# A change to a kernel

A Trainium2 kernel in raw Bass. Each change is traced through the code before it is run; then its result is given, and at the end why.

## The inputs

From the reference program:

~~~python
kernel_name = 'mk_audio_tower_d4_tok_aud1d256_r4_574c9d'
~~~

The reference program's inputs, by name, type and shape:

~~~text
x: float32 [64, 4000]
L0_attn_Wq: float32 [64, 64]
L0_attn_bq: float32 [64]
L0_attn_Wk: float32 [64, 64]
L0_attn_bk: float32 [64]
L0_attn_Wv: float32 [64, 64]
L0_attn_bv: float32 [64]
L0_attn_Wo: float32 [64, 64]
L0_attn_bo: float32 [64]
L0_ffn_Wr: float32 [64, 8]
L0_ffn_br: float32 [8]
L0_ffn_W1: float32 [8, 64, 128]
L0_ffn_b1: float32 [8, 128]
L0_ffn_W2: float32 [8, 128, 64]
L0_ffn_b2: float32 [8, 64]
L0_ffn_gamma: float32 [64]
L0_ffn_beta: float32 [64]
L1_attn_W_Q: float32 [64, 64]
L1_attn_W_K: float32 [64, 64]
L1_attn_W_V: float32 [64, 64]
L1_ffn_ln1_w: float32 [64]
L1_ffn_ln2_w: float32 [64]
L1_ffn_wq: float32 [64, 64]
L1_ffn_wk: float32 [32, 64]
L1_ffn_wv: float32 [32, 64]
L1_ffn_wo: float32 [64, 64]
L1_ffn_router_w: float32 [8, 64]
L1_ffn_w1: float32 [8, 170, 64]
L1_ffn_w2: float32 [8, 64, 170]
L1_ffn_w3: float32 [8, 170, 64]
L2_attn_W_embed: float32 [3, 192, 64]
L2_attn_b_embed: float32 [3, 192]
L2_attn_W_out: float32 [64, 192]
L2_attn_b_out: float32 [64]
L2_ffn_attention_mask: float32 [8, 1, 1, 1024]
L2_ffn_wr: float32 [64, 1]
L2_ffn_br: float32 [1]
L2_ffn_w1: float32 [64, 256]
L2_ffn_b1: float32 [256]
L2_ffn_w2: float32 [256, 64]
L2_ffn_b2: float32 [64]
L3_attn_Wqkv: float32 [64, 1536]
L3_attn_Wout: float32 [512, 64]
L3_attn_bout: float32 [64]
L3_ffn_gate_w: float32 [64, 8]
L3_ffn_gate_b: float32 [8]
L3_ffn_w1: float32 [8, 64, 256]
L3_ffn_b1: float32 [8, 256]
L3_ffn_w2: float32 [8, 256, 64]
L3_ffn_b2: float32 [8, 64]
~~~

## The kernel

This version passes the check below. Parts that the changes do not touch are left out, as marked.

~~~python
import itertools
import math
from contextlib import ExitStack
import numpy as np
import concourse.bass as bass
from concourse import mybir
F32 = mybir.dt.float32
BF16 = mybir.dt.bfloat16
ALU = mybir.AluOpType
ACT = mybir.ActivationFunctionType
AX = mybir.AxisListType
BATCH, SAMPLES = 64, 4000
C = 64
POINTS = 4 * (SAMPLES - 1) + 1
T = (POINTS - 64) // 64 + 1
PT = 125
OFF = T - PT
ROWS = (OFF, PT)
# ... lines 19 to 21 left out
BODIES = 4
TRANSPOSED = ("L2_attn_W_out",)
PER = {
    "att3.const_loaded": 5,
    "att3.yT_ready": 2,
    "att3.qk_ready": 5,
    "att3.qk_done": 5,
# ... lines 29 to 33 left out
    "att0.max_ready": 4,
# ... lines 35 to 44 left out
    "att1.max_ready": 4,
# ... lines 46 to 57 left out
    "att3.exp_ready": 16,
    "att3.kept": 2,
    "att3.loaded": 2,
# ... lines 61 to 68 stand in the diff
    "att3.scaled": 16,
    "att3.stored": 2,
    "att3.v0_ready": 2,
    "att3.v1_ready": 2,
    "att3.v_done": 2,
# ... lines 74 to 93 left out
    "ret1.qk_ready": 2,
# ... lines 95 to 139 left out
class Event:
# ... lines 141 to 148 left out
    def one(self):
        self.fired += 1
        return self.sem, self.unit
    def after(self, i, k=None):
        k = self.per - 1 if k is None else k
        return self.sem, (i * self.per + (self.per + k + 2)) * self.unit
    def before(self, i):
        return self.sem, (i * self.per + (self.per + 1)) * self.unit
    def lagging(self, i):
        return self.sem, (i * self.per + 1) * self.unit
    def latest(self, i):
        return self.after(i, (self.fired - 1) % self.per)
# ... lines 161 to 166 left out
    def one(self, u):
        self.fired += 1
        return self.sems[u], 16
    def after(self, n, u):
        return self.sems[u], (n - u) * (8 * self.per) + 16 * self.per + self.start
# ... lines 172 to 176 left out
        self.before, self.used = pr.last.events if pr.last else {}, []
# ... lines 178 to 206 left out
    def psum(self, name, shape, dt=F32):
        return self.ctx.enter_context(self.nc.psum_tensor(f"{self.name}_{name}", shape, dt))
# ... lines 209 to 237 left out
class Norm:
    def __init__(self, st, rows, groups, bodies=1, name="norm"):
# ... lines 240 to 250 left out
    def center(self, v, i, x, chain):
        v.reduce_sum(self.sum[:, :], x, AX.X).then_inc(*chain.one())
        v.wait_ge(*chain.latest(i))
        v.tensor_scalar(self.sum[:, :], self.sum[:, :], -1.0 / C, None, ALU.mult).then_inc(*chain.one())
        v.wait_ge(*chain.latest(i))
        v.tensor_tensor(self.xc[:, :, :], x, bc(self.sum[:, :], C), ALU.add).then_inc(*self.centered.one())
    def scale(self, v, i, k, x, out, eps, chain):
        v.wait_ge(*self.squared.after(i, k))
        v.reduce_sum(self.var[:, :], self.sq[:, :, :], AX.X).then_inc(*chain.one())
        v.wait_ge(*chain.latest(i))
# ... lines 261 to 475 left out
def pipelined(engine, front, main, steps=None):
# ... lines 477 to 485 left out
    def __init__(self, st, bodies, name="norm", rows=PT, groups=4, ways=1, about=True):
# ... lines 487 to 536 left out
def waves(engine, parts, steps, period=2):
# ... lines 538 to 553 left out
def since(n, first):
    return not isinstance(n, int) or n >= first
# ... lines 556 to 593 left out
class Rank:
# ... lines 595 to 599 left out
        self.earlier = st.sb("rank_earlier", [rows, EXPERTS * EXPERTS])
    def select(self, v, i, w, sel, chain):
# ... lines 602 to 605 left out
        v.wait_ge(*chain.latest(i))
# ... lines 607 to 609 left out
        v.wait_ge(*chain.latest(i))
        v.tensor_tensor(self.gt[:, :, :, :], self.gt[:, :, :, :], self.eq[:, :, :, :], ALU.add).then_inc(
            *chain.one())
        v.wait_ge(*chain.latest(i))
        v.reduce_sum(self.rank[:, :, :], self.gt[:, :, :, :], AX.X).then_inc(*chain.one())
        v.wait_ge(*chain.latest(i))
        return v.tensor_scalar(sel, self.rank[:, :, :], float(self.k), None, ALU.is_lt)
def stage_attention0(pr, A, h, mean_dram):
    H, D = 4, 16
    DV = D + 1
    ROOM = 128 // H
    STEPS, PERIOD = 8, 4
    WAVES, ROUNDS = 12, 8
    with Stage(pr, "att0") as st:
# ... lines 624 to 628 left out
        H1 = st.sb("H1", [PT, 2, 2, 2, C])
        ident = st.sb("ident", [128, 128])
# ... lines 631 to 638 left out
        xT = st.sb("xT", [2 * C, 2, T])
# ... lines 640 to 642 left out
        V = st.sb("V", [PT, 2, 2, 2 * H, 32])
# ... lines 644 to 664 left out
        block, before = pr.block, st.before
# ... lines 666 to 692 left out
        pX = st.psum("pX", [128, 512])
        pQ = st.psum("pQ", [128, 2, 512])
        pS = st.psum("pS", [PT, 4, 512])
        pO = st.psum("pO", [128, 512])
# ... lines 697 to 729 left out
        def _(pe):
# ... lines 731 to 775 left out
            def front(n, u, step):
                beside = since(n, 1)
                if step % 2 == 0:
# ... lines 779 to 781 left out
                    pe.wait_ge(*max_ready.after(n, d - 1))
# ... lines 783 to 795 left out
                if step == 3:
                    pe.wait_ge(*max_ready.after(n, 1))
                    st.held(pe)
                    turn_max(n, 0)
                if step == 7:
# ... lines 801 to 805 left out
                    ins.then_inc(*v_done.one())
            def main(n, u, step):
                if step == 1:
                    pe.wait_ge(*max_ready.after(n))
# ... lines 810 to 877 left out
        def _(a):
# ... lines 879 to 884 left out
            def proj(n, u, step):
                if step == 5:
                    a.wait_ge(*qk_done.after(n))
                    a.activation(qT[:, u % 2, :, :], pQ[:, :, 0:T], ACT.Identity, bias=bqk[:, 0:1])
                    a.activation(kT[:, u, :, :], pQ[:, :, T:2 * T], ACT.Identity, bias=bqk[:, 1:2]).then_inc(
# ... lines 890 to 900 left out
            def post(n, u, step):
                if step == 1:
                    a.wait_ge(*o_done.after(n))
                    a.activation(OT[:, :, :].rearrange("p b t -> p (b t)"), pO[:, 0:2 * T], ACT.Copy).then_inc(
                        *OT_ready.one())
                if step == 5:
                    a.wait_ge(*back.after(n))
                    a.activation(oT[:, :], pX[:, 0:T], ACT.Copy).then_inc(*oT_ready.one())
# ... lines 909 to 915 left out
        def _(v):
# ... lines 917 to 925 left out
            def add_max(n, u, b):
                v.wait_ge(*m_done.after(n, b))
                v.tensor_tensor(qmT[:, b, :], pQ[:, b, 0:T], qT[:, u % 2, b, :], ALU.add).then_inc(*qm_ready.one())
# ... lines 929 to 934 left out
            def proj(n, u, step):
                if step == 3:
                    v.wait_ge(*xT_done.after(n))
                    v.tensor_scalar(xT[:, u % 2, :], pO[:, 0:T], -10000.0, 10000.0, ALU.max, ALU.min).then_inc(
                        *xT_ready.one())
            def front(n, u, step):
                if step == 7:
                    v.wait_ge(*v_done.after(n))
# ... lines 943 to 946 left out
                if step % 2 == 0:
# ... lines 948 to 955 left out
                    ins.then_inc(*max_ready.one())
# ... lines 957 to 995 left out
def stage_router0(pr, A, mean_dram, extra, gates, chosen):
    capacity = float(math.ceil(BATCH * T * 1.25 / EXPERTS))
    E, B, F = EXPERTS, BATCH, 128
    with Stage(pr, "route") as st:
        mT = st.sb("mean", [C + 1, B])
        wr = st.sb("wr", [C + 1, E])
        ident = st.sb("ident", [128, 128])
# ... lines 1003 to 1032 left out
        block, before = pr.block, st.before
# ... lines 1034 to 1085 left out
        def _(v):
            v.wait_ge(*st.begun())
            st.held(v)
            def link(ins):
                ins.then_inc(*vec.one())
                v.wait_ge(*vec.latest(0))
            def softmax(k, src, dst, sig):
# ... lines 1093 to 1100 left out
                v.wait_ge(*sig.latest(0))
# ... lines 1102 to 1138 left out
def stage_ffn0(pr, A, h, extra, gates, chosen):
    E, F = EXPERTS, 128
    STEPS, PERIOD, WAVES = 4, 8, 16
    with Stage(pr, "ffn0") as st:
# ... lines 1143 to 1145 left out
        H1 = st.sb("H1", [PT, 2, 2, 2, C])
        ident = st.sb("ident", [128, 128])
# ... lines 1148 to 1152 left out
        xT = st.sb("xT", [2 * C, T])
# ... lines 1154 to 1161 left out
        scaled = st.sb("scaled", [PT, 4, C])
# ... lines 1163 to 1175 left out
        block, before = pr.block, st.before
# ... lines 1177 to 1215 left out
        pX = st.psum("pX", [128, 512])
# ... lines 1217 to 1414 left out
LOW = T + PT
def stage_retention1(pr, A, h):
    STEPS, WAVES, ROUNDS = 4, 6, 8
    with Stage(pr, "ret1") as st:
# ... lines 1419 to 1422 left out
        H1 = st.sb("H1", [PT, 2, 2, 2, C])
        ident = st.sb("ident", [128, 128])
# ... lines 1425 to 1427 left out
        xT = st.sb("xT", [2 * C, T])
        turn = st.sb("turn", [2 * C, 2, 2, T])
        qkT = st.sb("qkT", [2 * C, 2, T])
        V = st.sb("V", [PT, 2, 2, 2, C])
        P = st.sb("P", [PT, 2, LOW])
# ... lines 1433 to 1442 left out
        block, before = pr.block, st.before
# ... lines 1444 to 1471 left out
        pX = st.psum("pX", [128, 512])
        pR = st.psum("pR", [128, 2, 512])
        pV = st.psum("pV", [PT, 512])
        pS = st.psum("pS", [PT, 2, 512])
        pO = st.psum("pO", [PT, 512])
# ... lines 1477 to 1618 left out
def stage_attention1(pr, A, h, hx_dram, flatT_dram, mix_dram):
    H, D, KV = 4, 16, 2
# ... lines 1621 to 1623 left out
    STEPS, PERIOD, WAVES = 8, 4, 12
    with Stage(pr, "att1") as st:
# ... lines 1626 to 1631 left out
        H1 = st.sb("H1", [PT, 2, 2, 2, C])
        ident = st.sb("ident", [128, 128])
# ... lines 1634 to 1643 left out
        xT = st.sb("xT", [2 * C, 2, T])
        turn = st.sb("turn", [128, 2, 2, 2, T])
# ... lines 1646 to 1648 left out
        V = st.sb("V", [PT, PERIOD, 2, 2 * KV, 32])
# ... lines 1650 to 1684 left out
        block, before = pr.block, st.before
# ... lines 1686 to 1730 left out
        pX = st.psum("pX", [128, 512])
        pQ = st.psum("pQ", [128, 2, 512])
        pS = st.psum("pS", [PT, 4, 512])
        pO = st.psum("pO", [128, 512])
# ... lines 1735 to 1997 left out
        def _(a):
# ... lines 1999 to 2001 left out
            def pre(n, u, step):
                if step == 3:
                    norm.square_scalar(a, n)
                if step == 7:
                    a.wait_ge(*xT_done.after(n))
                    a.activation(xT[:, u % 2, :], pO[:, 0:T], ACT.Copy, scale=ln[:, 0:1]).then_inc(*xT_ready.one())
            def front(n, u, step):
                if step == 0:
                    a.wait_ge(*v_done.after(n))
                    a.activation(V[:, u, :, :, 0:D].rearrange("p t g d -> p (t g) d"),
                                 pQ[0:PT, 0, 0:4 * KV * D].rearrange("p (g d) -> p g d", d=D),
                                 ACT.Copy).then_inc(*v_ready.one())
# ... lines 2014 to 2020 left out
            def post(n, u, step):
                if step == 1:
                    a.wait_ge(*o_done.after(n))
                    a.activation(OT[:, :, :].rearrange("p b t -> p (b t)"), pO[:, 0:2 * T], ACT.Copy).then_inc(
                        *OT_ready.one())
                if step == 5:
                    a.wait_ge(*back.after(n))
                    a.activation(oT[:, :], pX[:, 0:T], ACT.Copy).then_inc(*oT_ready.one())
            def ends(n, u, step):
# ... lines 2030 to 2032 left out
                if step == 5:
# ... lines 2034 to 2036 left out
                    a.activation(flT[:, u % 2, :], pO[:, 0:T], ACT.Copy, scale=ln[:, 1:2]).then_inc(
# ... lines 2038 to 2042 left out
            def mixed(n, u, step):
                if step == 3:
# ... lines 2045 to 2047 left out
                    a.activation(mixT[:, u % 2, :], pO[0:2 * E, 0:T], ACT.Copy).then_inc(*mixT_ready.one())
            waves(a, (pre, nothing, front, main, post, ends, last, mixed), STEPS, PERIOD)
        @block.vector
        def _(v):
# ... lines 2052 to 2054 left out
            v.memset(V[:, :, :, :, :], 0.0).then_inc(*memset_done.one())
# ... lines 2056 to 2062 left out
            v.memset(V[:, :, :, :, D:DV], 1.0).then_inc(*memset_done.one())
            v.wait_ge(*memset_done.after(0))
            def add_max(n, u, b):
                v.wait_ge(*m_done.after(n, b))
                v.tensor_tensor(qmT[:, b, :], pQ[:, b, 0:T], qT[:, u % 2, b, :], ALU.add).then_inc(*qm_ready.one())
# ... lines 2068 to 2091 left out
            def front(n, u, step):
                if step % 2 == 0:
# ... lines 2094 to 2099 left out
                    v.tensor_reduce(M[:, 1, b, hd:hd + 2, D], pS[:, 2:4, 0:T], AX.X, ALU.max,
                                    negate=True).then_inc(*max_ready.one())
# ... lines 2102 to 2132 left out
            def mixed(n, u, step):
                def link(ins):
                    ins.then_inc(*vec.one())
                    v.wait_ge(*vec.latest(n))
# ... lines 2137 to 2167 left out
def split_weights(v, w, rest, hm, mh, lh, chain):
    top, low = slice(0, C), slice(C, 2 * C)
    def link(ins):
        ins.then_inc(*chain.one())
        v.wait_ge(*chain.latest(0))
# ... lines 2173 to 2180 left out
class Thirds:
    def __init__(self, st, name, columns):
        self.st = st
# ... lines 2184 to 2188 left out
    def split(self, e, n, u, x):
# ... lines 2190 to 2192 left out
        def link(ins):
            ins.then_inc(*self.chain.one())
            e.wait_ge(*self.chain.latest(n))
# ... lines 2196 to 2208 left out
def stage_experts1(pr, A, h, hx_dram, flatT_dram, mix_dram):
    E, NCH = EXPERTS, 12
    with Stage(pr, "moe1") as st:
# ... lines 2212 to 2217 left out
        ident = st.sb("ident", [128, 128])
        X = st.sb("X", [PT, 2, 2, 2, C])
        H1 = st.sb("H1", [PT, 2, 2, 2, C])
# ... lines 2221 to 2232 left out
        yT_ready = st.event("yT_ready", bodies=BODIES)
        turned = st.event("turned", bodies=BODIES)
        h_ready = st.event("h_ready", bodies=BODIES)
        block, before = pr.block, st.before
# ... lines 2237 to 2301 left out
        def _(pe):
# ... lines 2303 to 2329 left out
            def main(n, u, ahead):
                def outputs(first):
                    if first == 0:
                        pe.wait_ge(*yT_ready.before(n))
# ... lines 2334 to 2341 left out
                for step in range(NCH):
# ... lines 2343 to 2347 left out
                    if step == 9:
                        pe.wait_ge(*yT_ready.after(n))
# ... lines 2350 to 2357 left out
        def _(a):
# ... lines 2359 to 2363 left out
            def main(n, u, ahead):
                for step in range(NCH):
                    ahead(step)
                    if step == 6:
                        a.wait_ge(*y_done.after(n))
                        a.activation(yT[:, :], pY[:, 0:T], ACT.Copy).then_inc(*yT_ready.one())
# ... lines 2370 to 2396 left out
def stage_attention2(pr, A, h):
    TH, HEADS, W = T // 3, 3, 192
    WC = W // 2
    SCALE = C ** -0.5
    STEPS, PERIOD, WAVES, ROUNDS = 5, 6, 14, 8
    GR = 2 * HEADS
    EVEN = TH // 16 * 16
    with Stage(pr, "att2") as st:
# ... lines 2405 to 2407 left out
        H1 = st.sb("H1", [TH, 2, HEADS, 2, C])
        ident = st.sb("ident", [128, 128])
# ... lines 2410 to 2417 left out
        xT = st.sb("xT", [2 * C, 2, T])
        AT = st.sb("AT", [2 * C, 2, HEADS, TH])
        V = st.sb("V", [TH, 2, 2, HEADS * C])
        nb = st.sb("nb", [TH, GR])
        P = st.sb("P", [TH, 2, GR, TH])
        den = st.sb("den", [TH, 2, HEADS, 2])
        PTr = st.sb("PTr", [TH, GR * TH])
# ... lines 2425 to 2445 left out
        block, before = pr.block, st.before
# ... lines 2447 to 2451 left out
        def store(sp, n, u):
            sp.wait_ge(*h_ready.after(n))
            st.held(sp)
            for j, r, dst in parts(h, n):
                sp.dma_start(dst, H1[r, u, j, :, :]).then_inc(*stored.one(u))
# ... lines 2457 to 2470 left out
        pX = st.psum("pX", [128, 512])
        pA = st.psum("pA", [128, 512])
        pV = st.psum("pV", [TH, 2, 512])
        pS = st.psum("pS", [TH, 2, 512])
        pP = st.psum("pP", [TH, 512])
        pO = st.psum("pO", [TH, 512])
# ... lines 2477 to 2517 left out
        def _(pe):
# ... lines 2519 to 2554 left out
            def proj(n, u, step):
                if step == 2:
# ... lines 2557 to 2568 left out
                    ins.then_inc(*v_done.one())
# ... lines 2570 to 2580 left out
            def ends(n, u, step):
                if step == 1:
                    pe.wait_ge(*exp_ready.after(n))
                    pe.wait_ge(*pt_ready.before(n))
# ... lines 2585 to 2587 left out
                    ins.then_inc(*pt_done.one())
                if step == 3:
                    pe.wait_ge(*pt_ready.after(n))
# ... lines 2591 to 2602 left out
        def _(a):
# ... lines 2604 to 2609 left out
            def turn_in(n, u, step):
                if step == 4:
                    a.wait_ge(*xT_done.after(n))
                    a.activation(xT[:, u % 2, :], pX[:, 0:T], ACT.Copy).then_inc(*xT_ready.one())
            def proj(n, u, step):
                if step == 4:
                    a.wait_ge(*v_done.after(n))
                    if since(n, 2):
                        a.wait_ge(*o_done.after(n - 2))
                    a.activation(V[:, u % 2, :, :], pV[:, :, 0:HEADS * C], ACT.Copy).then_inc(*v_ready.one())
            def soft(n, u, step):
                if step == 1:
                    a.wait_ge(*max_ready.after(n))
                    if since(n, 2):
                        a.wait_ge(*pt_done.after(n - 2))
# ... lines 2625 to 2633 left out
        def _(v):
# ... lines 2635 to 2665 left out
            def soft(n, u, step):
                if step == 1:
                    v.wait_ge(*s_done.after(n))
                    v.wait_ge(*exp_ready.before(n))
                    v.tensor_reduce(nb[:, :].rearrange("p (b n) -> p b n", b=2),
                                    pS[:, :, 0:T].rearrange("p b (n k) -> p b n k", n=HEADS), AX.X, ALU.max,
                                    negate=True).then_inc(*max_ready.one())
            def ends(n, u, step):
                if step == 1:
                    v.wait_ge(*pt_done.after(n))
                    v.wait_ge(*o_done.before(n))
                    v.tensor_copy(PTr[:, :], pP[:, 0:GR * TH]).then_inc(*pt_ready.one())
# ... lines 2678 to 2698 left out
def stage_depths2(pr, A, h):
    F, KEEP = 256, int(0.5 * T) - 1
    STEPS, WAVES, ROUNDS = 5, 6, 8
    with Stage(pr, "mod2") as st:
# ... lines 2703 to 2706 left out
        H1 = st.sb("H1", [PT, 2, 2, 2, C])
        ident = st.sb("ident", [128, 128])
# ... lines 2709 to 2715 left out
        xT = st.sb("xT", [2 * C, T])
# ... lines 2717 to 2737 left out
        block, before = pr.block, st.before
# ... lines 2739 to 2771 left out
        pX = st.psum("pX", [128, 512])
# ... lines 2773 to 2781 left out
        def _(g):
# ... lines 2783 to 2796 left out
            def main(n, u, step):
# ... lines 2798 to 2803 left out
                if step == 4:
# ... lines 2805 to 2808 left out
                    g.tensor_tensor(g4(H1[:, u, :, :, :]), res[:, :, :], base[:, :, :], ALU.add).then_inc(
# ... lines 2810 to 2812 left out
        def _(pe):
# ... lines 2814 to 2828 left out
            def proj(n, u, step):
                if step == 2:
# ... lines 2831 to 2838 left out
                    for k in range(2):
                        for b in range(2):
                            r = slice(b * C, (b + 1) * C)
                            ins = pe.matmul(pH[:, b, k * T:(k + 1) * T], w1[r, k * 128:(k + 1) * 128], xT[r, :],
                                            start=True, stop=True)
                    ins.then_inc(*hid_done.one())
            def main(n, u, step):
# ... lines 2846 to 2855 left out
                if step == 1:
                    pe.wait_ge(*hid_ready.after(n))
                    pe.wait_ge(*yT_ready.before(n))
# ... lines 2859 to 2864 left out
                if step == 4:
                    pe.wait_ge(*yT_ready.after(n))
# ... lines 2867 to 2873 left out
        def _(a):
# ... lines 2875 to 2880 left out
            def turn_in(n, u, step):
                if step == 3:
                    a.wait_ge(*xT_done.after(n))
                    a.wait_ge(*hid_done.before(n))
                    a.activation(xT[:, :], pX[:, 0:T], ACT.Copy).then_inc(*xT_ready.one())
# ... lines 2886 to 2900 left out
            def main(n, u, step):
                if step == 1:
                    a.wait_ge(*y_done.after(n))
                    a.wait_ge(*turned.before(n))
                    a.activation(yT[:, :], pY[:, 0:T], ACT.Identity, bias=b2[:, 0:1]).then_inc(*yT_ready.one())
# ... lines 2906 to 2952 left out
def stage_attention3(pr, A, h):
    H, D, KNN = 8, 64, 32
    HP = H // 2
    STEPS, PLACES = 2 * HP, 6
# ... lines 2957 to 2959 left out
    with Stage(pr, "att3") as st:
# ... lines 2961 to 2964 left out
        H1 = st.sb("H1", [PT, 2, 2, 2, C])
        ident = st.sb("ident", [128, 128])
        wT = st.sb("wT", [128, 3, HP, C])
        wo = st.sb("wo", [128, HP, C])
        wqk = st.sb("wqk", [2 * C, H * C])
        wvo = st.sb("wvo", [2 * C, H * C])
        both = st.sb("both", [2 * C, 2 * C])
# ... lines 2972 to 2975 left out
        xT = st.sb("xT", [2 * C, 2, T])
# ... lines 2977 to 2980 left out
        qT = st.sb("qT", [128, 2, HP, 2, T])
        kT = st.sb("kT", [128, 2, 2, T])
        V = st.sb("V", [PT, 2, 2, 2, H * D])
        nb = st.sb("nb", [PT, 2, 2, 2])
        Z = st.sb("Z", [PT, 2, 2, 2, T])
        P = st.sb("P", [PT, 2, 2, 2, T])
        den = st.sb("den", [PT, 2, 2, 2])
        rden = st.sb("rden", [PT, 2, 2, 2])
        PTr = st.sb("PTr", [PT, 2, 2, 2 * T])
# ... lines 2990 to 2997 left out
        names = """xn_ready xT_done xT_ready sq_ready d_done near_ready rounds mask_ready qk_done qk_ready v_done
            v0_ready v1_ready s_done max_ready exp_ready rden_ready scaled pt_done pt_ready o_done yT_ready turned
            h_ready"""
        (xn_ready, xT_done, xT_ready, sq_ready, d_done, near_ready, rounds, mask_ready, qk_done, qk_ready, v_done,
         v0_ready, v1_ready, s_done, max_ready, exp_ready, rden_ready, scaled, pt_done, pt_ready, o_done, yT_ready,
# ... lines 3003 to 3005 left out
        def latest(event, n):
            return event.after(upto(n))
        block, before = pr.block, st.before
# ... lines 3009 to 3018 left out
        def store(sp, n, u):
            sp.wait_ge(*h_ready.after(n))
            st.held(sp)
            for ins in store_pair(sp, h, H1[:, u, :, :, :], n):
                ins.then_inc(*stored.one(u))
        @block.sync
        def _(sp):
# ... lines 3026 to 3028 left out
            const(sp, cl, wo[:, :, :], A["L3_attn_Wout"].rearrange("(k n) c -> n k c", k=HP))
            const(sp, cl, wT[:, :, :, :], A["att3_WT"].rearrange("(p k n) c -> n p k c", p=3, k=HP))
            const(sp, cl, bo[0:C, :], A["L3_attn_bout"].rearrange("(c o) -> c o", o=1))
            const(sp, cl, diag[:, :, :], A["const_self"])
            sp.wait_ge(*before["stored"].after(0, 0))
            sp.wait_ge(*before["stored"].after(1, 1))
# ... lines 3035 to 3043 stand in the diff
        @block.gpsimd
        def _(g):
# ... lines 3046 to 3048 left out
            def pre(n, u, x):
                s, place = divmod(x, PLACES)
                if place == 5:
# ... lines 3052 to 3056 left out
                    if s == 4:
                        norm.power(g, n)
# ... lines 3059 to 3065 stand in the diff
            def scale(n, j, c):
                own = P[:, j % 2, c, :, :]
                g.wait_ge(*rden_ready.after(n, 2 * j + c))
                g.tensor_tensor(own, own, bc(rden[:, j % 2, c, :], T), ALU.mult).then_inc(*scaled.one())
# ... lines 3070 to 3079 left out
        def _(pe):
# ... lines 3081 to 3084 left out
            for hp in range(HP):
                at = slice(hp * C, (hp + 1) * C)
                for b in range(2):
                    o = slice(b * C, (b + 1) * C)
# ... lines 3089 to 3095 stand in the diff
            pe.wait_ge(*memset_done.after(0))
# ... lines 3097 to 3117 stand in the diff
                            r = slice(b * C, (b + 1) * C)
                            pe.matmul(pQ[0:PT, b, t * T:(t + 1) * T], xT[r, u, t * OFF:t * OFF + PT], xT[r, u, :],
                                      start=True, stop=False)
                        for b in range(2):
                            r = slice(b * C, (b + 1) * C)
                            ins = pe.matmul(pQ[0:PT, b, t * T:(t + 1) * T], half[r, :], sqT[r, :], start=False,
                                            stop=True)
                    ins.then_inc(*d_done.one())
            def proj(n, u, x):
                s, place = divmod(x, PLACES)
# ... lines 3128 to 3137 stand in the diff
                        r = slice(b * C, (b + 1) * C)
# ... lines 3139 to 3147 stand in the diff
                        ins = pe.matmul(pQ[0:PT, b, :], xT[r, u, t * OFF:t * OFF + PT], wvo[r, :],
                                        start=True, stop=True)
                    ins.then_inc(*v_done.one())
            def scores(n, u, s):
# ... lines 3152 to 3180 stand in the diff
                    pe.wait_ge(*v0_ready.after(n))
                    pe.wait_ge(*v1_ready.after(n))
                st.held(pe)
                for kt in range(2):
                    for c in range(2):
                        hd = 2 * hp + c
                        ins = pe.matmul(pO[c * C:(c + 1) * C, b * T:(b + 1) * T],
                                        V[0:ROWS[kt], u, kt, b, hd * C:(hd + 1) * C],
                                        PTr[0:ROWS[kt], j % 2, c, kt * T:(kt + 1) * T],
                                        start=(j % HP == 0 and kt == 0), stop=(hp == HP - 1 and kt == 1))
                ins.then_inc(*o_done.one())
            def main(n, u, x):
# ... lines 3193 to 3215 stand in the diff
        @block.scalar
        def _(a):
            a.wait_ge(*st.begun())
            st.held(a)
            a.wait_ge(*const_loaded.after(0))
            a.wait_ge(*weights.after(0))
            def pre(n, u, x):
# ... lines 3223 to 3252 stand in the diff
                a.activation(yT[:, b, :], pO[:, b * T:(b + 1) * T], ACT.Identity, bias=bo[:, 0:1]).then_inc(
                    *yT_ready.one())
            def main(n, u, x):
# ... lines 3256 to 3271 stand in the diff
        @block.vector
        def _(v):
            v.wait_ge(*st.begun())
# ... lines 3275 to 3280 left out
            for b in range(2):
                r = slice(b * C, (b + 1) * C)
                v.tensor_copy(fold[r, :], ident[r, r])
# ... lines 3284 to 3290 stand in the diff
                ins = v.tensor_copy(wvo[:, :].rearrange("p (k n) -> p k n", k=HP)[:, :, at],
                                    bank[:, 0:HP * C].rearrange("p (k n) -> p k n", k=HP))
            ins.then_inc(*weights.one())
            v.wait_ge(*weights.after(0))
            def pre(n, u, x):
# ... lines 3296 to 3303 left out
                if s == 7:
                    v.wait_ge(*d_done.after(n))
                    v.wait_ge(*mask_ready.before(n))
                    for b in range(2):
                        v.tensor_tensor(near[:, b, :, :], pQ[0:PT, b, 0:2 * T].rearrange("p (t n) -> p t n", t=2),
# ... lines 3309 to 3319 left out
                        ins = v.match_replace(near[:, b, t, :], top8[:, b, t, :], near[:, b, t, :], TAKEN)
                ins.then_inc(*rounds.one())
            def proj(n, u, x):
# ... lines 3323 to 3333 stand in the diff
                    v.wait_ge(*rounds.after(n))
                    v.tensor_scalar(mask[:, u, :, :, :], near[:, :, :, :], TAKEN, NEG, ALU.not_equal,
                                    ALU.mult).then_inc(*mask_ready.one())
            def invert(n, j, c):
                r = j % 2
                v.wait_ge(*exp_ready.after(n, 2 * j + c))
                v.wait_ge(*scaled.after(n, 2 * (j - 2) + c))
                v.reciprocal(rden[:, r, c, :], den[:, r, c, :]).then_inc(*rden_ready.one())
            def main(n, u, x):
                s, place = divmod(x, PLACES)
                if place in (2, 3):
                    c = place - 2
                    v.wait_ge(*s_done.after(n, 2 * s + c))
                    v.wait_ge(*exp_ready.after(n, 2 * (s - 2) + c))
                    if s == 0:
# ... lines 3349 to 3355 stand in the diff
                if place in (0, 3) and s >= 1:
                    invert(n, s - 1, place // 3)
            def post(n, u, x):
                s, place = divmod(x, PLACES)
                if place in (0, 3) and s == 0:
                    invert(n, STEPS - 1, place // 3)
                if place == 0 and s == 6:
# ... lines 3363 to 3369 stand in the diff
        yield
        @block.sync
        def _(sp):
            closed(sp, store, stored)
def stage_switch3(pr, A, h, mix_dram, out):
# ... lines 3375 to 3378 left out
    STEPS, PLACES, PERIOD = E, 5, 4
    WAVES, ROUNDS = 8, 12
    with Stage(pr, "sw3") as st:
# ... lines 3382 to 3385 left out
        H1 = st.sb("H1", [PT, 2, 2, 2, C])
        ident = st.sb("ident", [128, 128])
# ... lines 3388 to 3399 left out
        xT = st.sb("xT", [2 * C, PERIOD, T])
# ... lines 3401 to 3412 left out
        Z = st.sb("Z", [2 * C, 2, T])
# ... lines 3414 to 3430 left out
        block, before = pr.block, st.before
# ... lines 3432 to 3454 left out
        def store(sp, n, u):
            sp.wait_ge(*h_ready.after(n))
            st.held(sp)
            for ins in store_pair(sp, out, H1[:, u, :, :, :], n):
# ... lines 3459 to 3480 left out
        pX = st.psum("pX", [128, 512])
# ... lines 3482 to 3513 left out
        def _(g):
# ... lines 3515 to 3530 left out
            def total(n, u, e):
# ... lines 3532 to 3534 left out
                g.tensor_tensor(own, own, Z[:, e % 2, :], ALU.add).then_inc(*added.one())
# ... lines 3536 to 3638 left out
        def _(a):
# ... lines 3640 to 3642 left out
            def gate(n, u, x):
# ... lines 3644 to 3646 left out
                if s == 0:
                    a.wait_ge(*xT_done.after(n))
                    a.activation(xT[:, u, :], pX[:, 0:T], ACT.Copy).then_inc(*xT_ready.one())
# ... lines 3650 to 3653 left out
                if s == 6:
# ... lines 3655 to 3657 left out
                    a.activation(coefT[:, u % 2, :], pX[0:2 * E, 0:T], ACT.Copy).then_inc(*coefT_ready.one())
# ... lines 3659 to 3826 left out
    both = np.zeros((36, (T + 1) // 2, 2, 64), f)
# ... lines 3828 to 3962 left out
~~~

## The check

Each version is built for the chip and then run in the instruction-level simulator with its race detector on. The run must end, and the outputs must be finite and agree with the reference within bounds. A version can fail by a data race, a semaphore race, a deadlock, NaN or inf, wrong values, a read of memory that it has not written, or a refusal by the build. The simulator fills memory that was never written with NaN and refuses most reads of bytes that still belong to an earlier tile. The race detector takes semaphore waits and drains, with what follows from them, as order. Queue order serves between TensorE's matmuls and transposes, except in the row-tile case below; on another engine it does not order a compute instruction's write after an earlier compute instruction's read, whatever the distance. It also counts as data races, when nothing orders them, two engines on one PSUM bank and 32-partition quadrant, reads included; two matmuls from different row tiles of one tiling mode into one bank and quadrant; and two Pool instructions in which different Q7 cores both read or both write the same 16 partitions, the cores being counted from each operand's start partition. A wait on an engine's compute instruction covers its earlier compute instructions. Most reads of SBUF or PSUM bytes last written under another tensor's name are refused, padding included.

## Change 1, to the kernel above

~~~diff
--- before.py
+++ after.py
@@ -61,8 +61,8 @@
     "att3.max_ready": 16,
     "att3.near_ready": 2,
     "att3.o_done": 8,
-    "att3.pt_done": 16,
-    "att3.pt_ready": 16,
+    "att3.pt_done": 8,
+    "att3.pt_ready": 8,
     "att3.rden_ready": 16,
     "att3.rounds": 16,
     "att3.s_done": 16,
@@ -3035,9 +3035,10 @@
             opened(sp, ahead, keep)
         yield
         pQ = st.psum("pQ", [128, 2, 512])
-        pS = st.psum("pS", [PT, 4, 512])
-        pP = st.psum("pP", [128, 512])
+        pS = st.psum("pS", [PT, 2, 512])
+        pP = st.psum("pP", [PT, 2, 512])
         pO = st.psum("pO", [128, 512])
+        pX = st.psum("pX", [128, 512])
         @block.sync
         def _(sp):
             streamed(sp, ahead, keep, store, 4)
@@ -3059,7 +3060,7 @@
                     if s == 5:
                         g.wait_ge(*xT_done.before(n))
                         norm.scale(g, n, g4(xn[:, :, :, :])).then_inc(*xn_ready.one())
-                if s == 7 and place == 1:
+                if s == 6 and place == 5:
                     g.wait_ge(*xT_ready.after(n))
                     g.wait_ge(*d_done.before(n))
                     g.tensor_tensor(sqT[:, :], xT[:, u, :], xT[:, u, :], ALU.mult).then_inc(*sq_ready.one())
@@ -3089,7 +3090,7 @@
                     for c in range(2):
                         r = slice(c * D, (c + 1) * D)
                         pe.matmul(pQ[o, c, at], wT[r, 0, hp, :], wT[r, 1, hp, :], start=True, stop=True)
-                    for c, bank in ((0, pP), (1, pO)):
+                    for c, bank in ((0, pX), (1, pO)):
                         r = slice(c * D, (c + 1) * D)
                         ins = pe.matmul(bank[o, at], wT[r, 2, hp, :], wo[r, hp, :], start=True, stop=True)
             ins.then_inc(*folded.one())
@@ -3097,21 +3098,19 @@
             pe.wait_ge(*weights.after(0))
             def pre(n, u, x):
                 s, place = divmod(x, PLACES)
-                if place != 5:
-                    return
-                if s == 6:
+                if place == 3 and s == 6:
                     pe.wait_ge(*xn_ready.after(n))
-                    pe.wait_ge(*qk_ready.after(n - 1))
+                    pe.wait_ge(*xT_ready.before(n))
                     st.held(pe)
                     for t in range(2):
-                        ins = pe.transpose(pQ[:, 0, t * OFF:t * OFF + ROWS[t]],
+                        ins = pe.transpose(pX[:, 256 + t * OFF:256 + t * OFF + ROWS[t]],
                                            xn[0:ROWS[t], t, :, :].rearrange("p b c -> p (b c)"),
                                            ident[0:ROWS[t], 0:ROWS[t]])
                     ins.then_inc(*xT_done.one())
-                if s == 7:
+                if place == 2 and s == 7:
                     pe.wait_ge(*sq_ready.after(n))
-                    if since(n, 3):
-                        pe.wait_ge(*h_ready.after(n - 3))
+                    pe.wait_ge(*v0_ready.before(n))
+                    pe.wait_ge(*v1_ready.before(n))
                     st.held(pe)
                     for t in range(2):
                         for b in range(2):
@@ -3128,10 +3127,7 @@
                 if place == 2 and s < 5:
                     if s == 0:
                         pe.wait_ge(*near_ready.after(n))
-                    elif s >= 3:
-                        pe.wait_ge(*v0_ready.after(n, s - 3))
-                        pe.wait_ge(*v1_ready.after(n, s - 3))
-                    if s:
+                    else:
                         pe.wait_ge(*qk_ready.after(n, s - 1))
                     st.held(pe)
                     for b in range(2):
@@ -3139,9 +3135,13 @@
                         ins = pe.matmul(pQ[:, b, 0:T], wqk[r, s * 128:(s + 1) * 128] if s < HP else both[r, :],
                                         xT[r, u, :], start=True, stop=True)
                     ins.then_inc(*qk_done.one())
-                if place == 5 and s in (2, 3):
-                    t = s - 2
-                    pe.wait_ge(*qk_ready.after(n, s))
+                if place == 2 and s in (5, 6):
+                    t = s - 5
+                    if t == 0:
+                        pe.wait_ge(*qk_ready.after(n))
+                    else:
+                        pe.wait_ge(*v0_ready.after(n, 0))
+                        pe.wait_ge(*v1_ready.after(n, 0))
                     st.held(pe)
                     for b in range(2):
                         r = slice(b * C, (b + 1) * C)
@@ -3152,29 +3152,30 @@
                 b, hp = divmod(s, HP)
                 if s == 0:
                     pe.wait_ge(*qk_ready.after(n))
-                pe.wait_ge(*max_ready.after(n, 2 * (s - 2) + 1))
+                pe.wait_ge(*max_ready.after(n, 2 * (s - 1) + 1))
                 st.held(pe)
                 for t in range(2):
                     for c in range(2):
                         r = slice(c * D, (c + 1) * D)
-                        ins = pe.matmul(pS[:, 2 * (s % 2) + c, t * T:(t + 1) * T],
+                        ins = pe.matmul(pS[:, c, t * T:(t + 1) * T],
                                         qT[r, u, hp, b, t * OFF:t * OFF + PT], kT[r, u, b, :], start=True,
                                         stop=True, tile_position=(c * D, 0))
                         if t:
                             ins.then_inc(*s_done.one())
-            def turn(n, j, c):
-                pe.wait_ge(*scaled.after(n, 2 * j + c))
-                pe.wait_ge(*pt_ready.after(n, 2 * j + c - 1))
+            def turn(n, j):
+                pe.wait_ge(*scaled.after(n, 2 * j + 1))
+                pe.wait_ge(*pt_ready.after(n, j - 1))
                 st.held(pe)
-                for t in range(2):
-                    for kt in range(2):
-                        ins = pe.transpose(pP[0:PT, kt * T + t * OFF:kt * T + t * OFF + ROWS[t]],
-                                           P[0:ROWS[t], j % 2, c, t, kt * OFF:kt * OFF + PT],
-                                           ident[0:ROWS[t], 0:ROWS[t]])
+                for c in range(2):
+                    for t in range(2):
+                        for kt in range(2):
+                            ins = pe.transpose(pP[:, c, kt * T + t * OFF:kt * T + t * OFF + ROWS[t]],
+                                               P[0:ROWS[t], j % 2, c, t, kt * OFF:kt * OFF + PT],
+                                               ident[0:ROWS[t], 0:ROWS[t]])
                 ins.then_inc(*pt_done.one())
             def values(n, u, j):
                 b, hp = divmod(j, HP)
-                pe.wait_ge(*pt_ready.after(n, 2 * j + 1))
+                pe.wait_ge(*pt_ready.after(n, j))
                 if hp == 0:
                     pe.wait_ge(*yT_ready.after(n - 1, b))
                 if j == 0:
@@ -3193,23 +3194,23 @@
                 s, place = divmod(x, PLACES)
                 if place == 1:
                     scores(n, u, s)
-                if place in (0, 3) and s >= 2:
-                    turn(n, s - 2, place // 3)
+                if place == 3 and s >= 2:
+                    turn(n, s - 2)
                 if place == 4 and s >= 3:
                     values(n, u, s - 3)
             def post(n, u, x):
                 s, place = divmod(x, PLACES)
-                if place in (0, 3) and s < 2:
-                    turn(n, s + STEPS - 2, place // 3)
+                if place == 3 and s < 2:
+                    turn(n, s + STEPS - 2)
                 if place == 4 and s < 3:
                     values(n, u, s + STEPS - 3)
-                if place == 5 and s == 5:
+                if place == 3 and s == 5:
                     pe.wait_ge(*yT_ready.after(n))
-                    pe.wait_ge(*latest(qk_ready, n + 2))
+                    pe.wait_ge(*h_ready.before(n))
                     st.held(pe)
                     for t in range(2):
                         for b in range(2):
-                            ins = pe.matmul(pQ[0:PT, 1, t * 128 + b * C:t * 128 + (b + 1) * C],
+                            ins = pe.matmul(pX[0:PT, t * 128 + b * C:t * 128 + (b + 1) * C],
                                             yT[:, b, t * OFF:t * OFF + PT], fold[:, :], start=True, stop=True)
                     ins.then_inc(*turned.one())
             waves(pe, (pre, proj, main, post), STEPS * PLACES)
@@ -3223,30 +3224,30 @@
                 s, place = divmod(x, PLACES)
                 if place == 5 and s == 6:
                     a.wait_ge(*xT_done.after(n))
-                    a.activation(xT[:, u, :], pQ[:, 0, 0:T], ACT.Copy).then_inc(*xT_ready.one())
+                    a.activation(xT[:, u, :], pX[:, 256:256 + T], ACT.Copy).then_inc(*xT_ready.one())
             def proj(n, u, x):
                 s, place = divmod(x, PLACES)
                 if place == 3 and s < 5:
                     a.wait_ge(*qk_done.after(n, s))
                     a.activation(qT[:, u, s, :, :] if s < HP else kT[:, u, :, :], pQ[:, :, 0:T],
                                  ACT.Copy).then_inc(*qk_ready.one())
-                if place == 5 and s in (2, 3):
+                if place == 3 and s in (5, 6):
                     if since(n, 2):
                         a.wait_ge(*o_done.after(n - 2))
-                    a.wait_ge(*v_done.after(n, s - 2))
-                    a.activation(V[:, u, s - 2, 0, :], pQ[0:PT, 0, :], ACT.Copy).then_inc(*v0_ready.one())
+                    a.wait_ge(*v_done.after(n, s - 5))
+                    a.activation(V[:, u, s - 5, 0, :], pQ[0:PT, 0, :], ACT.Copy).then_inc(*v0_ready.one())
             def exps(n, j, c):
                 r = j % 2
                 a.wait_ge(*max_ready.after(n, 2 * j + c))
-                a.wait_ge(*pt_done.after(n, 2 * (j - 2) + c))
+                a.wait_ge(*pt_done.after(n, j - 2))
                 for t in range(2):
                     ins = a.activation(P[:, r, c, t, :], Z[:, r, c, t, :], ACT.Exp, scale=-1.0,
                                        bias=nb[:, r, c, t:t + 1], accum_out=den[:, r, c, t:t + 1])
                 ins.then_inc(*exp_ready.one())
-            def evict(n, j, c):
-                a.wait_ge(*pt_done.after(n, 2 * j + c))
+            def evict(n, j):
+                a.wait_ge(*pt_done.after(n, j))
                 a.wait_ge(*o_done.after(n, j - 2))
-                a.activation(PTr[:, j % 2, c, :], pP[0:PT, 0:2 * T], ACT.Copy).then_inc(*pt_ready.one())
+                a.activation(PTr[:, j % 2, :, :], pP[:, :, 0:2 * T], ACT.Copy).then_inc(*pt_ready.one())
             def outputs(n, b):
                 a.wait_ge(*o_done.after(n, (b + 1) * HP - 1))
                 a.wait_ge(*turned.before(n))
@@ -3256,16 +3257,16 @@
                 s, place = divmod(x, PLACES)
                 if place in (0, 2) and s >= 1:
                     exps(n, s - 1, place // 2)
-                if place in (1, 4) and s >= 2:
-                    evict(n, s - 2, place // 4)
+                if place == 4 and s >= 2:
+                    evict(n, s - 2)
                 if place == 5 and s == 6:
                     outputs(n, 0)
             def post(n, u, x):
                 s, place = divmod(x, PLACES)
                 if place in (0, 2) and s == 0:
                     exps(n, STEPS - 1, place // 2)
-                if place in (1, 4) and s < 2:
-                    evict(n, s + STEPS - 2, place // 4)
+                if place == 4 and s < 2:
+                    evict(n, s + STEPS - 2)
                 if place == 5 and s == 2:
                     outputs(n, 1)
             waves(a, (pre, proj, main, post), STEPS * PLACES)
@@ -3284,7 +3285,7 @@
                 for c in range(2):
                     v.tensor_copy(both[r, c * C:(c + 1) * C], ident[r, r])
             v.wait_ge(*folded.after(0))
-            for c, bank in ((0, pP), (1, pO)):
+            for c, bank in ((0, pX), (1, pO)):
                 at = slice(c * C, (c + 1) * C)
                 v.tensor_scalar(wqk[:, :].rearrange("p (k n) -> p k n", k=HP)[:, :, at],
                                 pQ[:, c, 0:HP * C].rearrange("p (k n) -> p k n", k=HP), SCALE, None, ALU.mult)
@@ -3323,11 +3324,11 @@
                 s, place = divmod(x, PLACES)
                 if place in (1, 4):
                     select(n, s, place // 4)
-                if place == 5 and s in (2, 3):
+                if place == 5 and s in (5, 6):
                     if since(n, 2):
                         v.wait_ge(*o_done.after(n - 2))
-                    v.wait_ge(*v_done.after(n, s - 2))
-                    v.tensor_copy(V[:, u, s - 2, 1, :], pQ[0:PT, 1, :]).then_inc(*v1_ready.one())
+                    v.wait_ge(*v_done.after(n, s - 5))
+                    v.tensor_copy(V[:, u, s - 5, 1, :], pQ[0:PT, 1, :]).then_inc(*v1_ready.one())
                 if place == 5 and s == 7:
                     if since(n, 2):
                         v.wait_ge(*max_ready.after(n - 2))
@@ -3349,7 +3350,7 @@
                         v.wait_ge(*mask_ready.after(n))
                     st.held(v)
                     for t in range(2):
-                        ins = v.tensor_tensor_reduce(Z[:, s % 2, c, t, :], pS[:, 2 * (s % 2) + c, t * T:(t + 1) * T],
+                        ins = v.tensor_tensor_reduce(Z[:, s % 2, c, t, :], pS[:, c, t * T:(t + 1) * T],
                                                      mask[:, u, s // HP, t, :], -1.0, -TAKEN, ALU.add, ALU.min,
                                                      nb[:, s % 2, c, t:t + 1])
                     ins.then_inc(*max_ready.one())
@@ -3363,7 +3364,7 @@
                     v.wait_ge(*turned.after(n))
                     v.wait_ge(*kept.after(n, u))
                     v.wait_ge(*stored.lagging(n, u))
-                    v.tensor_tensor(H1[:, u, :, :, :].rearrange("p t b c -> p (t b c)"), pQ[0:PT, 1, 0:256],
+                    v.tensor_tensor(H1[:, u, :, :, :].rearrange("p t b c -> p (t b c)"), pX[0:PT, 0:256],
                                     X[:, u, :, :, :].rearrange("p t b c -> p (t b c)"), ALU.add).then_inc(
                         *h_ready.one())
             waves(v, (pre, proj, main, post), STEPS * PLACES)
~~~

### Trace

1. Hunks in order.
- PER: `pt_done` and `pt_ready` go from 16 to 8.
- PSUM: `pS` 4 banks to 2, `pP` 1 to 2, new `pX` of one bank.
- Pool: the square moves from s 7 place 1 to s 6 place 5.
- PE fold: `pX` replaces `pP`.
- PE pre: transposes go to `pX` columns 256 up at s 6 place 3, with new waits. The distance matmuls go to s 7 place 2.
- PE proj: waits are simplified. V moves to place 2, s 5 and 6.
- PE scores, turn, values: single-buffered `pS`; both c per turn; `pt_ready` indexed by j.
- PE post: `turned` writes `pX[0:PT, 0:256]` at s 5 place 3.
- ACT: reads `pX`, V at place 3, one evict per j.
- DVE: fold reads `pX`, V at s 5 and 6, scores from `pS[:, c]`, h from `pX`.

2. Shapes. POINTS = 15997, T = 249, PT = 125, OFF = 124, ROWS = (124, 125). The banks are 2 + 2 + 2 + 1 + 1 = 8, so PSUM is exactly full. In `pX` the transposes use columns 256 to 504 and the turned rows 0 to 255. The column ranges are disjoint, but both lie in one 2 KiB bank.

3. Pipeline offsets. The old lines `h_ready.after(n - 3)` in pre and `latest(qk_ready, n + 2)` in post fix the layout: in a wave whose pre handles p, proj handles p-1, main p-2 and post p-3. The body of `waves` is left out.

4. Does the `pt` recount hold? `turn(n, j)` increments once per j and `evict(n, j)` once per j, giving 8 each per pair. `exps` waits `pt_done.after(n, j - 2)`; for j = 0 that is the previous pair's j = 6. `turn(j - 2)` is issued at s = j and exps(j) at s = j + 1, so P's slot is free in time. `values(j)` at s = j + 3 needs evict(j), issued at s = j + 2 place 4. There is no cycle here.

5. Are `pP` reads covered? Per c and kt the transposes write columns kt·249 + 0..123 and kt·249 + 124..248 over all 125 partitions, which is all of 0 to 497. The evict reads `pP[:, :, 0:2 * T]`, exactly those. The next turn waits `pt_ready.after(n, j - 1)`.

6. `pS` with one buffer: scores s waits `max_ready.after(n, 2 * (s - 1) + 1)`. For s = 1 this is index 1, the DVE's last read for s = 0; for s = 7 it is 13; for s = 0 it is the previous pair's 15. Row tile c writes only bank c, so the row-tile rule is met.

7. `pQ`. Projection s = 0 waits `near_ready`, s = 1..4 wait `qk_ready` s-1, V t = 0 waits all five, and V t = 1 waits `v0_ready` and `v1_ready` index 0. The distance matmuls at s 7 place 2 wait `v0_ready.before(n)` and `v1_ready.before(n)`, meaning both reads for p-1, issued at s 6 places 3 and 5. That bank pair is ordered throughout. Pool's square at s 6 place 5 follows `xT_ready.after(n)`, which ACT gives from transposes issued at place 3, so it does not lock.

8. Fold: `pX` is written by row tile 0 and `pO` by row tile 1; DVE reads both after `folded`, and PE waits `weights.after(0)` before the waves. That closes the set-up use of `pX`.

9. `pX` in steady state, for one wave with pre p:
- s 5 place 3, PE: turned matmuls of p-3 into columns 0 to 255.
- s 6 place 0, DVE: after `v.wait_ge(*turned.after(n))`, reads `pX[0:PT, 0:256]` and fires `h_ready` for p-3.
- s 6 place 3, PE: transposes of p into columns 256 up.
- s 6 place 5, ACT: reads columns 256 to 504.

10. Turned against the earlier ACT read of p-1: the distance matmuls of p-1 waited `sq_ready`, and Pool's square waited `xT_ready` for p-1, so PE is already behind that read. `h_ready.before(n)` covers the DVE read for p-4. This write is ordered.

11. Transposes of p against the DVE read of p-3: what orders them? The block waits `xn_ready.after(n)` and `xT_ready.before(n)`. The second is ACT's read for p-1, a wave old. The first is Pool's scale at s 5 place 5, which needs normalisation of p done earlier and gives no edge from a DVE read at s 6. No printed wait there names `h_ready` for p-3; the line `pe.wait_ge(*h_ready.after(n - 3))` was removed from pre.

12. Does another PE wait reach it indirectly? Scores at s 6 place 1 wait `max_ready` index 11, fired by DVE at s 5 place 3. V at s 6 place 2 waits `v1_ready` index 0, fired by DVE at s 5 place 5. `turn` with j = 4 at s 6 place 3 waits `scaled` index 9, resting on `invert(n, 4, 1)` at s 5 place 3. Each comes before the DVE's h read at s 6 place 0, and a wait covers only an instruction and earlier ones. The `pt_ready` index 3 that the same turn waits comes from ACT at s 5 place 4. Parts of Pool's code are left out; its printed waits (`rden_ready`, `xT_done`, `xT_ready`, `d_done`) give no such edge.

13. So the DVE read (partitions 0 to 124) and the PE transposes (128 partitions) share one bank and all four quadrants with nothing between them. The Trainium skill's PSUM page counts disjoint columns of one bank and quadrant as a collision, and asks for guarding by bank and quadrant rather than by address. The separate column ranges therefore do not help. ACT's read at s 6 place 5 waits only `xT_done`, so it too is unordered with the DVE read, and two readers collide as well.

14. First occurrence: the first wave with post and pre both active, p = 3, h of pair 0 against the transposes of pair 3. The h read additionally waits `kept` and `stored.lagging`, DMA signals that can delay it past place 3.

15. Weighing: counts, shapes, `pQ`, `pS` and `pP` close. The open place is `pX`, shared by two uses whose second PE write lacks an edge from the DVE's h read. The missing order holds on every schedule, so the race detector should report a PSUM bank conflict before any value is compared. The remaining doubt is an edge hidden in omitted Pool or norm lines.

Verdict before the run: it fails with a data race (chance of passing: 9 in 100).

### Result

The version failed with a data race.

~~~text
PsumBankConflict: PSUM bank conflict (core 0): PE WRITE(att3_pO) and the earlier Activation READ(att3_pO) both use PSUM bank 6, partitions 0-31, and nothing orders them: the earlier instruction is Activation instruction #2301 and engine PE is only synchronized with Activation instructions through #2300.
Prior Instruction I-18816 : ACT Activation wait:S[att3_turned]>=R[Activation_tmp_18747] out=[dt.float32@att3_yT_set+249:[[498, 128], [1, 249]]] in=[dt.float32@att3_pO_set+249:[[512, 128], [1, 249]], dt.float32@att3_bo_set:[[1, 128], [1, 1]], 1, 0] func=ActivationFunctionType.Identity  update:S[att3_yT_ready]++1
Current Instruction I-17417 :  PE Matmult out=[dt.float32@att3_pO_set:[[512, 64], [1, 249]]] in=[dt.float32@att3_PTr_set:[[1992, 124], [1, 249]], dt.float32@att3_V_set+2048:[[4096, 124], [1, 64]]] start_tensor_calc=True stop_tensor_calc=False tile_size=(128, 64) tile_position=(0, 0) 
~~~

## Trying a fix

PE's first `values` matmul, in `pO` columns 0 to 248, is unordered after Activation #2301, the `outputs` read from column 249; PE is synchronized through #2300. `yT_ready.after(n - 1, b)` with b = 0 counts only the previous pair's first read; its second runs at s 2 place 5, the write at s 3 place 4. Before, turn (1, 1) waited for the evict at s 3 place 1, after that read. `pe.wait_ge(*pt_ready.after(n, j - 1))` now reaches only s 2 place 4. At j = 4 the read of half 0 at s 6 place 5 lost the same cover. `yT_ready.after(n, b - 1)` names the immediately preceding read in both cases. Steps 11 to 13's `pX` gap comes later in that wave; the transposes need `h_ready` of n - 3.

~~~diff
--- before.py
+++ after.py
@@ -3102,4 +3102,6 @@
                     pe.wait_ge(*xn_ready.after(n))
                     pe.wait_ge(*xT_ready.before(n))
+                    if since(n, 3):
+                        pe.wait_ge(*h_ready.after(n - 3))
                     st.held(pe)
                     for t in range(2):
@@ -3178,5 +3180,5 @@
                 pe.wait_ge(*pt_ready.after(n, j))
                 if hp == 0:
-                    pe.wait_ge(*yT_ready.after(n - 1, b))
+                    pe.wait_ge(*yT_ready.after(n, b - 1))
                 if j == 0:
                     pe.wait_ge(*v0_ready.after(n))
~~~

With two increments per pair, `b - 1` gives the previous pair's second read and then this pair's first; both are issued before the matching write, so neither wait closes a cycle. The `h_ready` wait follows `turned` at s 5 place 3 and the DVE read at s 6 place 0, and through `xT_done` it also orders ACT's `pX` read. No count or PSUM total changes. Likely to pass; the remaining risk is another incidental edge lost in left-out norm or Pool lines. Chance of passing: 85 in 100.

The patched version passed the check.

The patched version passed the check, which confirms that the edits together suffice; it was not run on a chip. It cures the fault: each first write into a half of `pO` now waits for the preceding ACT read. No run tested the `h_ready` wait or the j = 4 order alone. The j = 4 write of the pair before the reported one ran earlier and was not reported, so another edge may have ordered it although the evict no longer did: PE's `sq_ready` wait at s 7 place 2 follows ACT's `xT_ready` at s 6 place 5, which covers the `outputs` read at that place if ACT issues `main` before `pre` there. The left-out `waves` decides that. The transposes give up overlap with the DVE read of `pX`, and with the `kept` and `stored` DMAs on which it waits.

## Why change 1 failed

The deciding rule is the check's, and the Trainium skill's PSUM page agrees: a TensorE write and a ScalarE read in one bank and quadrant collide even at disjoint columns. Before the change, a later evict stood between the `outputs` read and the next `values` write, and `turn` waited for it. A chip is harmed whenever the two accesses overlap in time; not run.

The trace in hindsight. The predicted outcome was right, but by another cause: step 13 chose `pX`, transposes against the DVE h read, while the message names `pO`, PE against ACT. Step 15's "The open place is `pX`" is false: `pO` was open too, and no step examined `pO` in steady state. Step 4 placed the evicts but never set `outputs` beside them. Step 14's "First occurrence" can hold only for the suspected `pX` pair, not for the first fault: in the same wave `values(0)` stands at s 3 place 4, before s 6 place 3.

The message does not test the `pX` suspicion. The patched version adds `h_ready.after(n - 3)` there, but no run tried it without that wait, so a second fault stays likely, not shown. Step 10's chain through `sq_ready` likely holds. Steps 3 and 9 rested on the left-out `waves`.

To carry over. When two waits per step are merged into one, list every access on the waited engine that the removed wait also covered. Check each access to a PSUM bank against the next access by another engine to the same bank and quadrant, whatever the columns.
